# A change to a kernel

A Trainium2 kernel in raw Bass. Each change is traced through the code before it is run; then its result is given, and at the end why.

## The inputs

From the reference program:

~~~python
kernel_name = 'mk_seq_postln_d1_jaxref_r8_7f47a7'
~~~

The reference program's inputs, by name, type and shape:

~~~text
L0_attn_x_BSE: float32 [4, 1024, 128]
L0_attn_w_q: float32 [128, 16, 64]
L0_attn_w_k: float32 [128, 16, 64]
L0_attn_w_v: float32 [128, 16, 64]
L0_attn_w_o: float32 [128, 16, 64]
L0_ffn_W_exp: float32 [128, 512]
L0_ffn_b_exp: float32 [512]
L0_ffn_up_weights: float32 [9, 256, 2, 2]
L0_ffn_up_bias: float32 [512]
L0_ffn_down_weights: float32 [9, 256, 2, 2]
L0_ffn_W_con: float32 [512, 128]
L0_ffn_b_con: float32 [128]
L0_ffn_down_bias: float32 [128]
~~~

## The kernel

This version passes the check below. Parts that the changes do not touch are left out, as marked.

~~~python
from contextlib import ExitStack
import concourse.bass as bass
from concourse import mybir
from concourse.alu_op_type import AluOpType as ALU
ACT = mybir.ActivationFunctionType
F32 = mybir.dt.float32
F32R = mybir.dt.float32r
AX_X = mybir.AxisListType.X
P = 128
B, S, D = 4, 1024, 128
H, K = 16, 64
PAIRS = H // 2
UNITS = B * PAIRS
TILES = S // P
CH = 512
CHUNKS = S // CH
TPC = CH // P
HID = 512
HT = HID // P
STAGES = 9
BLOCK_STAGES = 7
DOWN_LAG = 3
EPS = 1e-5
LOWEST = -3.0e38
STEPS = [(qc, kt) for qc in range(CHUNKS) for kt in range(TPC * (qc + 1))]
NS = len(STEPS)
START = [max(0, kt * P - qc * CH) for qc, kt in STEPS]
DIAG = [kt >= TPC * qc for qc, kt in STEPS]
ND = sum(DIAG)
SUMS = [(2 if START[s] else 1) if STEPS[s][1] == 1 else int(STEPS[s][1] > 1) for s in range(NS)]
NA = sum(SUMS)
PRING = 9
LAST_OF = [max(s for s in range(NS) if STEPS[s][0] == qc) for qc in range(CHUNKS)]
FIRST_OF = [min(s for s in range(NS) if STEPS[s][0] == qc) for qc in range(CHUNKS)]
def diags_until(s):
    return sum(DIAG[:s])
def adds_until(s):
    return sum(SUMS[:s]) if s >= 0 else -sum(SUMS[s:])
def adds_reading(s):
    return adds_until(s + 2 if STEPS[s][1] == 0 else s + 1)
PV_AFTER = {1: [-5, -4, -3, -2, -1], 8: [0, 1, 2, 3], 9: [4, 5, 6]}
PV_LEFT = [s + NS for ss in PV_AFTER.values() for s in ss if s < 0]
assert sorted(s % NS for ss in PV_AFTER.values() for s in ss) == list(range(NS))
MAXES = [("max", ((h, 0, 0), (h, 1, 0))) for h in range(2)]
# ... lines 45 to 49 left out
BETWEEN, BEHIND, LATE = range(3)
FILL = [[[], [], []] for _ in range(NS)]
# ... lines 52 to 62 left out
COMPOSE_AFTER = [4, 5, 9]
RECIP_AFTER = 2
SCALE_AFTER = 6
OUT_AT = ((11, 1), (11, 2))
FILLERS = [(s, place, f) for s in range(NS) for place in range(3) for f in FILL[s][place]]
EARLY = ("proj", 0, 0)
LAST_PROJ = ("proj", 1, 1)
assert sum(f[0] == "max" for _, _, f in FILLERS) == len(MAXES)
STAGE_UNIT = [1 + 5 * n // 3 for n in range(2 * STAGES + 1)]
COMPOSE = {}
# ... lines 73 to 76 left out
assert all(len(ops) == 1 for ops in COMPOSE.values()) and max(unit for unit, _ in COMPOSE) < UNITS
NWORK = 4
LAY_UNITS = TILES // 2
LAY_AT = (8, 2)
EARLY_GROUPS = 2 * (B - 1)
LAST_NORM_AT = (1, 1)
LAST_SCALE = 4
X1_AT = {("x1", g): (UNITS - 1, g + 2 + 4 * (g > 2), 2) for g in range(EARLY_GROUPS)} | {("w2", 0): (UNITS - 1, 11, 2)}
NORMALISE_AT = {t: ((t // TILES + 1) * PAIRS + 3 + t % TILES, 10) for t in range((B - 2) * TILES)}
NORMALISE_AT |= {t: ((B - 1) * PAIRS + 3 + t % TILES // 2, 9 + t % 2) for t in range((B - 2) * TILES, (B - 1) * TILES)}
DEVIATION_AT = {(b + 1) * PAIRS + 2: b for b in range(B - 1)}
OUT_BACK = {0: 1, 1: 2}
W1_SPLIT_AT = (UNITS - 1, 1)
def unit_fillers(u):
    b, n = u // PAIRS, u % PAIRS
    rows = []
    for s, place, f in FILLERS:
        if f[0] == "norm":
            missing = u < 1
        elif f == EARLY:
            missing = u + 2 >= UNITS
        elif f[0] == "v":
            missing = u + 1 >= UNITS
        else:
            missing = u + 1 >= UNITS
        if not missing:
            rows.append(LAST_NORM_AT + (f,) if f[0] == "norm" and u == UNITS - 1 else (s, place, f))
    if u >= 2:
        rows.append(OUT_AT[u % 2] + (("out", u % 2, u - OUT_BACK[u % 2]),))
    rows += [(s, place, f) for f, (unit, s, place) in X1_AT.items() if unit == u]
    if 0 < b < B - 1 and n < LAY_UNITS:
        rows.append(LAY_AT + (("lay", b + 1, n),))
    return sorted(rows, key=lambda row: row[:2])
PREFETCH = [("proj", 0, 0), ("v", 0), ("proj", 1, 0), ("proj", 0, 1), ("v", 1), ("proj", 1, 1)] + MAXES + [("mt",), ("proj", 0, 0)]
# ... lines 111 to 119 left out
LAST_NORM, LAST_OUT = n, n + 1
def fillers_at(u, s, place):
    return [(f, n) for at, p, f, n in SCHEDULE[u] if (at, p) == (s, place)]
NSC = 2
# ... lines 124 to 137 left out
def post_norm_layer(nc, x, w_q, w_k, w_v, w_o, W_exp, b_exp, up_w, up_b, down_w, W_con, b_con, down_b, out):
    ctx = ExitStack()
    with ctx:
        def sb(name, shape, dt=F32):
            return ctx.enter_context(nc.sbuf_tensor(name, shape, dt))
        def sem(name):
            return ctx.enter_context(nc.semaphore(name))
        X = sb("X", [P, B * TILES, D])
        XTH = sb("XTH", [P, 2 * S], F32R)
        XTL = sb("XTL", [P, 2 * S], F32R)
        WQKV = sb("WQKV", [P, 3, H * K])
        WOT = sb("WOT", [P, PAIRS, D])
        OT = sb("OT", [P, 3, CHUNKS, CH])
        QH = sb("QH", [P, 2, 2, S], F32R)
        QL = sb("QL", [P, 2, 2, S], F32R)
        KHL = sb("KHL", [P, 2, 2, S], F32R)
        KH1 = sb("KH1", [P, 2, 2, S], F32R)
        PR = sb("PR", [P, PRING, 2, CH])
        SUM = sb("SUM", [P, 3, 2, CH])
        VLO = sb("VLO", [P, 4, TPC, 2 * K])
        VHI = sb("VHI", [P, 2, TPC, 2 * K])
        WST = sb("WST", [P, 2, 2, P], F32R)
        WSV = sb("WSV", [P, 2, 2 * P], F32R)
        CMASK = sb("CMASK", [P, CH])
        IDN = sb("IDN", [P, P])
        ONES = sb("ONES", [P, K])
        R0 = sb("R0", [P, CH])
        R = sb("R", [P, CHUNKS, CH])
        RCOL = sb("RCOL", [P, 2, 4 * CH // P])
        RROW = nc.dram_tensor("RROW", [2, CHUNKS * CH], F32, kind="Internal").ap()
        MP = sb("MP", [P, 2 * TILES, 2])
        NEGM = sb("NEGM", [P, P])
        NROW = sb("NROW", [2 * TILES, P], F32R)
        MV = sb("MV", [P, B * TILES, 2])
        BS = sb("BS", [P, TPC, 6])
        RSTD = sb("RSTD", [P, B * TILES])
        HALF = sb("HALF", [P, B * TILES])
        W1 = sb("W1", [P, HID])
        SW = sb("SW", [P, 2 * HID])
        W2 = sb("W2", [P, HT, D])
        BC = sb("BC", [P, D])
        BIAS1 = sb("BIAS1", [P, HT])
        ot_flat = OT[:, :, :, :].rearrange("p a q c -> p (a q c)")
        inner_w = [ot_flat[0:HT, st * 2 * P:(st + 1) * 2 * P] for st in range(BLOCK_STAGES)]
        BLOCKS = R[0:HT, 0, 0:P]
        w_raw = PR[:, :, :, :].rearrange("p a h c -> p (a h c)")
# ... lines 184 to 190 left out
        BROW = R0[0:1, :]
        w2t = W2[:, :, :].rearrange("p t d -> p (t d)")
        x1_hi_slots = [T[:, 0, h, c * CH:(c + 1) * CH] for T in (QH, QL) for h in range(2) for c in range(CHUNKS)]
        x1_lo_slots = [T[:, 0, h, c * CH:(c + 1) * CH] for T in (KHL, KH1) for h in range(2) for c in range(CHUNKS)]
        W1H = WST[:, :, :, :].rearrange("p a n c -> p (a n c)")
        W1L = WSV[:, :, :].rearrange("p a c -> p (a c)")
        G = [w_raw[:, i * HT * CH:(i + 1) * HT * CH].rearrange("p (t c) -> p t c", t=HT) for i in range(DOWN_LAG + 1)]
        SC = [ctx.enter_context(nc.psum_tensor(f"SC{i}", [P, CH], F32)) for i in range(NSC)]
        O = [ctx.enter_context(nc.psum_tensor(f"O{i}", [P, CH], F32)) for i in range(2)]
        WORK = [ctx.enter_context(nc.psum_tensor(f"WORK{i}", [P, CH], F32)) for i in range(NWORK)]
        in_x, in_w = [sem("in_x0"), sem("in_x1")], sem("in_w")
        in_exp, in_wo, in_con, in_b, in_bc = sem("in_exp"), sem("in_wo"), sem("in_con"), sem("in_b"), sem("in_bc")
        in_rows, blocks_done, brow_in = sem("in_rows"), sem("blocks_done"), sem("brow_in")
# ... lines 204 to 211 left out
        brow_made, rstd_made, w2_made, w2_copied = sem("brow_made"), sem("rstd_made"), sem("w2_made"), sem("w2_copied")
# ... lines 213 to 221 left out
        scores_ready, exp_done, mask_done = sem("scores_ready"), sem("exp_done"), sem("mask_done")
        pv_done, add_done, o_free = sem("pv_done"), sem("add_done"), sem("o_free")
        h1_added, stats_made = sem("h1_added"), sem("stats_made")
        x1_made, x1t_made, x1t_copied = sem("x1_made"), sem("x1t_made"), sem("x1t_copied")
        x1t_hi, w1_hi, w1_lo = sem("x1t_hi"), sem("w1_hi"), sem("w1_lo")
        hid_ready, gelu_done, y_ready, h2_made = sem("hid_ready"), sem("gelu_done"), sem("y_ready"), sem("h2_made")
        out_made, out_stored = sem("out_made"), sem("out_stored")
        EXP_CREDIT, PV_CREDIT, ADD_CREDIT, O_CREDIT = NSC, PRING, PRING + 2, 2
        LAY = [("x", g) for g in range(2 * CHUNKS)] + [("wo", g) for g in range(CHUNKS)] + [("con", 0)]
        def lays_after(n):
            return [CHUNKS + (n - 8) // 2] if n >= 8 and n % 2 == 0 and CHUNKS + (n - 8) // 2 < len(LAY) else []
        assert CHUNKS + (len(PREFETCH) - 9) // 2 >= len(LAY)
        lay_banks = [SC[0][:, :], SC[1][:, :], O[0][:, :], O[1][:, :]]
        hid_banks = [SC[0][:, :], SC[1][:, :], WORK[(LAST_NORM - 1) % NWORK][:, :],
                     WORK[LAST_NORM % NWORK][:, :]]
        y_banks = [WORK[LAST_OUT % NWORK], WORK[(LAST_OUT + 1) % NWORK]]
        x_tiles = x.rearrange("b (t p) d -> p (b t) d", p=P)
        out_tiles = out.rearrange("b (t p) d -> p (b t) d", p=P)
        def tokens_of(u):
            return u // PAIRS % 2 * S
        def v_units(u):
            return (u + 1, 4, 0) if u % 2 else (u, 2, TPC)
        def values(u, kt):
            return VLO[:, u % 4, kt, :] if kt < TPC else VHI[:, u % 2, kt - TPC, :]
        def keys_of(part, qt):
            lo = part * CH
            return lo, min(CH, (qt + 1) * P - lo)
        def ones_sums(unit, qc):
            return SUM[:, (unit * CHUNKS + qc) % 3, :, :]
        def attended(pair, qc):
            return OT[:, pair % 3, qc, :]
        def prob(unit, s, n=None):
            qc, kt = STEPS[s]
            n = CH - START[s] if n is None else n
            return PR[:, (unit * NS + s) % PRING, :, 0:n]
        block = ctx.enter_context(nc.Block())
        @block.sync
        def _(sp):
            sp.dma_start(X[:, 0:TILES, :], x_tiles[:, 0:TILES, :]).then_inc(in_x[0], 16)
            for n, w in enumerate((w_q, w_k, w_v)):
                sp.dma_start(WQKV[:, n, :], w.rearrange("e h k -> e (h k)")).then_inc(in_w, 16)
            sp.dma_start(BLOCKS, b_exp.rearrange("(a n) -> a n", a=HT)).then_inc(in_b, 16)
            sp.dma_start(up_b_row, up_b.rearrange("(a n) -> a n", a=1)).then_inc(in_b, 16)
            sp.dma_start(W1[:, :], W_exp).then_inc(in_exp, 16)
            def stage_weights(n):
                if n > 0:
                    sp.wait_ge(composed, 3 * n)
                w, st = (up_w, n) if n < STAGES else (down_w, 2 * STAGES - 1 - n)
                src = w[st:st + 1].rearrange("a k i o -> a (k i o)").broadcast_to([P, 2 * HID])
                sp.dma_start(SW[:, :], src).then_inc(stage_in, 16)
# ... lines 272 to 291 left out
            def rows(unit):
                par = unit % 2
                sp.wait_ge(nrow_made, (unit + 1))
                for h in range(2):
                    row = K if h == 0 else 0
                    dst = QL[row:row + 1, par, h, :].rearrange("a (t c) -> a t c", t=TILES)
                    sp.dma_start(dst.bitcast(F32), NROW[h * TILES:(h + 1) * TILES, :].bitcast(F32)).then_inc(m_landed, 16)
            def inverses(unit):
                sp.wait_ge(sums_out, unit + 1)
                sp.dma_start(RCOL[:, 0, :], R0[0:P:P // 4, :].rearrange("a (p e) -> a p e", p=P // 4)).then_inc(sums_landed, 16)
                sp.wait_ge(recip_made, unit + 1)
                sp.wait_ge(o_free, unit * CHUNKS + O_CREDIT)
                sp.dma_start(RROW.rearrange("h (p e) -> (h p) e", p=K), RCOL[:, 1, :]).then_inc(recip_landed, 16)
                sp.wait_ge(recip_landed, unit * 16 + 16)
                for h in range(2):
                    sp.dma_start(R[h * K:(h + 1) * K, :, :].rearrange("p q c -> p (q c)"),
                                 RROW[h:h + 1, :].broadcast_to([K, CHUNKS * CH])).then_inc(inverse_landed, 16)
# ... lines 309 to 325 left out
                    if STAGE_UNIT[n] - 1 == u:
                        stage_weights(n)
            inverses(UNITS - 1)
            sp.wait_ge(m_landed, 32 * UNITS)
            for c in range(CHUNKS):
                sp.wait_ge(dup_landed[c], 64 * UNITS)
            for g in range(B * CHUNKS):
                sp.wait_ge(out_made, (g + 1) * TPC)
                sp.dma_start(out_tiles[:, g * TPC:(g + 1) * TPC, :],
                             X[:, g * TPC:(g + 1) * TPC, :]).then_inc(out_stored, 16)
            sp.wait_ge(out_stored, 16 * B * CHUNKS)
        @block.gpsimd
        def _(pool):
            nc.gpsimd.memset(IDN[:], 0.0).then_inc(pool_self, 1)
            nc.gpsimd.memset(CMASK[:], 0.0).then_inc(pool_self, 1)
            pool.wait_ge(pool_self, 1)
            nc.gpsimd.affine_select(out=IDN[:], in_=IDN[:], compare_op=ALU.not_equal, fill=1.0, base=0,
                                    pattern=[[-1, P]], channel_multiplier=1).then_inc(idn_set, 1)
            pool.wait_ge(pool_self, 2)
            nc.gpsimd.affine_select(out=CMASK[:, CH - P:], in_=CMASK[:, CH - P:], compare_op=ALU.is_ge, fill=LOWEST,
                                    base=0, pattern=[[-1, P]], channel_multiplier=1).then_inc(consts_set, 1)
            nc.gpsimd.memset(ONES[:], 1.0).then_inc(consts_set, 1)
            nc.gpsimd.memset(HALF[:], -0.5).then_inc(half_set, 1)
            pool.wait_ge(half_set, 1)
            nc.gpsimd.memset(KH1[K:P, :, 0, :].bitcast(F32), 1.0).then_inc(ones_rows_set, 1)
            pool.wait_ge(ones_rows_set, 1)
            nc.gpsimd.memset(KH1[0:K, :, 1, :].bitcast(F32), 1.0).then_inc(ones_rows_set, 1)
            pool.wait_ge(ones_rows_set, 2)
            pool.sem_inc(add_done, ADD_CREDIT)
            pool_n = 2
            pool.wait_ge(in_b, 32)
            pool.wait_ge(in_rows, 16 * STAGES)
            for st in range(STAGES):
                y, scratch, w = (BLOCKS, block_scratch, inner_w[st]) if st < BLOCK_STAGES else \
                    (BROW, row_scratch, outer_w[st - BLOCK_STAGES])
                if st == BLOCK_STAGES:
                    pool.sem_inc(blocks_done, 1)
                    pool.wait_ge(brow_in, 16)
                for part in range(3):
                    butterfly_op(nc.gpsimd, y, scratch, w, st, True, part).then_inc(pool_self, 1)
                    pool_n += 1
                    if part > 0:
                        pool.wait_ge(pool_self, pool_n)
            nc.gpsimd.tensor_tensor(BROW[:, :], BROW[:, :], up_b_row, ALU.add).then_inc(brow_made, 1)
            fill = nc.gpsimd.to_reg(0.0)
            def mask(unit, s):
                if not DIAG[s]:
                    return
                pool.wait_ge(exp_done, (unit * (2 * NS) + (2 * s + 2 + EXP_CREDIT)))
                pool.sem_inc(pool_passed, 1)
                tri = prob(unit, s, P)
                nc.gpsimd.affine_select(out=tri, in_=tri, compare_op=ALU.is_ge, fill=fill, base=0,
                                        pattern=[[0, 2], [1, P]], channel_multiplier=-1).then_inc(mask_done, 1)
            def add(unit, s):
                qc, kt = STEPS[s]
                if kt == 0:
                    return
                if DIAG[s]:
                    pool.wait_ge(mask_done, (unit * (ND) + diags_until(s + 1)))
                else:
                    pool.wait_ge(exp_done, (unit * (2 * NS) + (2 * s + 2 + EXP_CREDIT)))
                total = ones_sums(unit, qc)[:, :, START[s]:]
                if kt > 1:
                    pool.wait_ge(add_done, (unit * (NA) + (adds_until(s) + ADD_CREDIT)))
                    nc.gpsimd.tensor_tensor(total, total, prob(unit, s), ALU.add).then_inc(add_done, 1)
                    return
                if unit + qc > 1:
                    pool.wait_ge(sums_out, unit - 1 + qc)
                first = prob(unit, FIRST_OF[qc])
                if START[s]:
                    pool.sem_inc(pool_passed, 1)
                    nc.gpsimd.tensor_copy(ones_sums(unit, qc)[:, :, 0:START[s]], first[:, :, 0:START[s]]).then_inc(add_done, 1)
                nc.gpsimd.tensor_tensor(total, first[:, :, START[s]:], prob(unit, s), ALU.add).then_inc(add_done, 1)
            def compose(n):
                st, part = n // 3, n % 3
                if n == 0:
                    pool.wait_ge(in_exp, 16)
                if n == 3 * STAGES:
                    pool.wait_ge(laid_copied, len(LAY))
                if part == 0:
                    pool.wait_ge(stage_in, 16 * (st + 1))
                if n > 0 and part != 1:
                    pool.wait_ge(composed, n)
                y, stage = (W1[:, :], st) if st < STAGES else (w2t, 2 * STAGES - 1 - st)
                butterfly_op(nc.gpsimd, y, None, SW[:, :], stage, st < STAGES, part).then_inc(composed, 1)
            deviations = [0]
            def deviation(lo, hi):
                rs = RSTD[:, lo:hi]
                nc.gpsimd.tensor_scalar(rs, MV[:, lo:hi, 1], EPS, None, ALU.add).then_inc(eps_added, 1)
                deviations[0] += 1
                pool.wait_ge(eps_added, deviations[0])
                nc.gpsimd.tensor_tensor(rs, rs, HALF[:, 0:hi - lo], ALU.pow).then_inc(rstd_made, 1)
            for u in range(UNITS):
                if u in DEVIATION_AT:
                    b = DEVIATION_AT[u]
                    pool.wait_ge(stats_made, (b + 1) * TILES)
                    deviation(b * TILES, (b + 1) * TILES)
                for s in range(NS):
                    mask(u, s)
                    if s > 0:
                        add(u, s - 1)
                    for n in COMPOSE.get((u, s), []):
                        compose(n)
                add(u, NS - 1)
            pool.wait_ge(stats_made, B * TILES)
            deviation((B - 1) * TILES, B * TILES)
            for g in range(B * CHUNKS):
                pool.wait_ge(x1_made, (g + 1) * TPC)
                pool.wait_ge(stats_made, (B * CHUNKS + g + 1) * TPC)
                deviation(g * TPC, (g + 1) * TPC)
        @block.tensor
        def _(pe):
            def lay(n):
                what, g = LAY[n]
                if what == "x":
                    pe.wait_ge(in_x[g >= CHUNKS], 16)
                    tiles = [X[:, g * TPC + i, :] for i in range(TPC)]
                elif what == "wo":
                    pe.wait_ge(in_wo, 16)
                    tiles = [wo_nat[:, (g * TPC + i) * P:(g * TPC + i + 1) * P] for i in range(TPC)]
                else:
                    pe.wait_ge(in_con, 16)
                    tiles = [wcon_nat[:, i, :] for i in range(HT)]
                if n >= 4:
                    pe.wait_ge(laid_copied, n - 3)
                for i, tile in enumerate(tiles):
                    t = nc.tensor.transpose(lay_banks[n % 4][:, i * P:(i + 1) * P], tile, IDN[:])
                t.then_inc(laid_made, 1)
            pe.wait_ge(idn_set, 1)
            for n in range(CHUNKS):
                lay(n)
            def take_work(at):
                if at >= NWORK:
                    pe.wait_ge(work_free[at % NWORK], at // NWORK)
                return WORK[at % NWORK]
            def evacuated(at):
                pe.wait_ge(work_free[at % NWORK], (at // NWORK + 1))
            def filler(u, f, at):
                w = take_work(at)
                if f[0] == "proj":
                    _, n, c = f
                    unit = u + 1 + (f == EARLY)
                    if f == EARLY:
                        pe.wait_ge(weights_lo, unit + 1)
                    cols = slice(tokens_of(unit) + c * CH, tokens_of(unit) + (c + 1) * CH)
                    nc.tensor.matmul(w[:, :], WST[:, 0, n, :], XTH[:, cols], start=True, stop=False)
                    nc.tensor.matmul(w[:, :], WST[:, 1, n, :], XTH[:, cols], start=False, stop=False)
                    t = nc.tensor.matmul(w[:, :], WST[:, 0, n, :], XTL[:, cols], start=False, stop=True)
                elif f[0] == "v":
                    unit, _, tile = v_units(u)
                    if f[1] == 0:
                        pe.wait_ge(v_weights_lo, unit // 2 + 1)
                    for i in range(2):
                        lo = tokens_of(unit) + (tile + 2 * f[1] + i) * P
                        out = w[:, i * 2 * P:(i + 1) * 2 * P]
                        nc.tensor.matmul(out, XTH[:, lo:lo + P], WSV[:, 0, :], start=True, stop=False)
                        nc.tensor.matmul(out, XTH[:, lo:lo + P], WSV[:, 1, :], start=False, stop=False)
                        t = nc.tensor.matmul(out, XTL[:, lo:lo + P], WSV[:, 0, :], start=False, stop=True)
                elif f[0] == "max":
                    pieces = f[1]
                    unit, nxt = u + 1, (u + 1) % 2
                    for c in range(CHUNKS):
                        if f == MAXES[c * CHUNK0_MAXES]:
                            evacuated(NUMBER[u - (c == 0), ("proj", 0, c)])
                            evacuated(NUMBER[u, ("proj", 1, c)])
                            pe.wait_ge(dup_landed[c], (unit + 1) * 64)
                    at_col = 0
                    for h, qt, part in pieces:
                        lo, n = keys_of(part, qt)
                        t = nc.tensor.matmul(w[:, at_col:at_col + n], QH[:, nxt, h, qt * P:(qt + 1) * P],
                                             KHL[:, nxt, h, lo:lo + n], start=True, stop=True)
                        at_col += n
                elif f[0] == "mt":
                    pe.wait_ge(negm_made, u + 2)
                    t = nc.tensor.transpose(w[:, 0:P], NEGM[:, :], IDN[:])
                elif f[0] == "lay":
                    for i in range(2):
                        t = nc.tensor.transpose(w[:, i * P:(i + 1) * P], X[:, f[1] * TILES + 2 * f[2] + i, :], IDN[:])
                elif f[0] == "out":
                    _, qc, last = f
                    pe.wait_ge(o_free, last * CHUNKS + qc + 1 + O_CREDIT)
                    for k in range(TPC):
                        for pair in (last - 1, last):
                            t = nc.tensor.matmul(w[:, k * P:(k + 1) * P], attended(pair, qc)[:, k * P:(k + 1) * P],
                                                 WOT[:, pair % PAIRS, :], start=pair < last, stop=pair == last)
                elif f[0] == "x1":
                    pe.wait_ge(x1_made, (f[1] + 1) * TPC)
                    for i in range(TPC):
                        t = nc.tensor.transpose(w[:, i * P:(i + 1) * P], X[:, f[1] * TPC + i, :], IDN[:])
                elif f[0] == "w2":
                    pe.wait_ge(composed, 6 * STAGES)
                    for i in range(HT):
                        t = nc.tensor.transpose(w[:, i * P:(i + 1) * P], w2t[:, i * P:(i + 1) * P], IDN[:])
                else:
                    norm(w, u - 1)
                    return
                t.then_inc(work_ready, 1)
            def norm(w, unit):
                pe.wait_ge(add_done, (unit + 1) * NA + ADD_CREDIT)
                M = P // 4
                for h in range(2):
                    for qc in range(CHUNKS):
                        at_row = (h * CHUNKS + qc) * M
                        t = nc.tensor.matmul(w[at_row:at_row + M, :], ONES[:, 0:M], ones_sums(unit, qc)[:, h, :],
                                             start=True, stop=True)
                t.then_inc(work_ready, 1)
# ... lines 532 to 547 left out
            def fill(u, s, place):
                for f, n in fillers_at(u, s, place):
                    filler(u, f, n)
            def pv(unit, s):
                qc, kt = STEPS[s]
                n = CH - START[s]
                if kt == 0:
                    pe.wait_ge(o_free, (unit * (CHUNKS) + (qc + 1)))
                if DIAG[s]:
                    pe.wait_ge(mask_done, (unit * (ND) + diags_until(s + 1)))
                else:
                    pe.wait_ge(exp_done, (unit * (2 * NS) + (2 * s + 2 + EXP_CREDIT)))
                p = prob(unit, s)
                for h in range(2):
                    t = nc.tensor.matmul(O[qc][h * K:(h + 1) * K, START[s]:], values(unit, kt)[:, h * K:(h + 1) * K],
                                         p[:, h, :], start=kt == 0, stop=s == LAST_OF[qc])
                t.then_inc(pv_done, 1)
            def window(u):
                for s in range(NS):
                    scores(u, s)
                    fill(u, s, BEHIND)
                    for ps in PV_AFTER.get(s, []):
                        if ps >= 0:
                            pv(u, ps)
                        elif u > 0:
                            pv(u - 1, NS + ps)
                    fill(u, s, LATE)
# ... lines 575 to 580 left out
            pe.wait_ge(brow_made, 1)
            pe.wait_ge(laid_copied, len(LAY) - 3)
            for i in range(HT):
                t = nc.tensor.matmul(lay_banks[len(LAY) % 4][:, i:i + 1], BROW[:, i * P:(i + 1) * P], ONES[0:1, 0:1],
                                     start=True, stop=True)
            t.then_inc(laid_made, 1)
            pe.wait_ge(ones_rows_set, 2)
            pe.wait_ge(laid_copied, len(LAY) + 1)
            for u in range(UNITS):
                window(u)
            for s in PV_LEFT:
                pv(UNITS - 1, s)
            norm(take_work(LAST_NORM), UNITS - 1)
            pe.wait_ge(exp_done, UNITS * 2 * NS + EXP_CREDIT)
            def transpose_x1(g):
                for i in range(TPC):
                    pe.wait_ge(x1_made, g * TPC + i + 1)
                    t = nc.tensor.transpose(O[g % 2][:, i * P:(i + 1) * P], X[:, g * TPC + i, :], IDN[:])
                t.then_inc(x1t_made, 1)
            def up(g):
                pe.wait_ge(x1t_copied, g + 1)
                pe.wait_ge(w1_lo, 1)
                for t_ in range(HT):
                    if g == 0 and t_ >= 2:
                        evacuated(LAST_NORM - 3 + t_)
                    if g > 0:
                        pe.wait_ge(gelu_done, (g - 1) * HT + t_ + 1)
                    rows = slice(t_ * P, (t_ + 1) * P)
                    nc.tensor.matmul(hid_banks[t_], W1H[:, rows], x1_hi_slots[g], start=True, stop=False)
                    nc.tensor.matmul(hid_banks[t_], W1L[:, rows], x1_hi_slots[g], start=False, stop=False)
                    nc.tensor.matmul(hid_banks[t_], W1H[:, rows], x1_lo_slots[g], start=False,
                                     stop=True).then_inc(hid_ready, 1)
            def down(g):
                pe.wait_ge(gelu_done, (g + 1) * HT)
                if g < 2:
                    evacuated(LAST_OUT + g)
                    evacuated(NUMBER[UNITS - 1, ("w2", 0)])
                else:
                    pe.wait_ge(h2_made, g - 1)
                for i in range(TPC):
                    for t_ in range(HT):
                        t = nc.tensor.matmul(y_banks[g % 2][:, i * P:(i + 1) * P], G[g % (DOWN_LAG + 1)][:, t_, i * P:(i + 1) * P],
                                             W2[:, t_, :], start=t_ == 0, stop=t_ == HT - 1)
                t.then_inc(y_ready, 1)
            for g in range(DOWN_LAG):
                up(g)
            for qc in range(CHUNKS):
                filler(UNITS + qc, ("out", qc, UNITS - 1), LAST_OUT + qc)
            for g in range(DOWN_LAG, B * CHUNKS):
                up(g)
                down(g - DOWN_LAG)
# ... lines 632 to 636 left out
        def _(act):
            def hi(dst, src):
                return nc.scalar.activation(dst, src, ACT.Copy)
            def stage_weights(unit):
                col = unit % PAIRS * P
                hi(WST[:, 0, :, :], WQKV[:, 0:2, col:col + P]).then_inc(weights_hi, 1)
            def stage_v_weights(unit):
                col = unit % PAIRS * P
                hi(WSV[:, 0, :], WQKV[:, 2, col:col + 2 * P]).then_inc(v_weights_hi, 1)
            nc.scalar.preload_act_table_set("natural_log_exp_and_others")
            def lay(n):
                act.wait_ge(laid_made, n + 1)
                hi(XTH[:, n * CH:(n + 1) * CH], lay_banks[n % 4]).then_inc(xt_hi, 1)
            for n in range(CHUNKS):
                lay(n)
            act.wait_ge(in_w, 48)
            stage_weights(0)
            stage_v_weights(0)
            def evacuate(u, f, at):
# ... lines 656 to 662 left out
                if f[0] == "proj":
# ... lines 664 to 666 left out
                    T = QH if n == 0 else KHL
                    hi(T[0:K, nxt, 0, cols], w[0:K, :])
                    hi(T[K:P, nxt, 1, cols], w[K:P, :]).then_inc(qk_hi, 1)
                elif f[0] == "v":
# ... lines 671 to 673 left out
                    V = VHI if tile else VLO
# ... lines 675 to 684 left out
            def exp(unit, s, h):
                qc, kt = STEPS[s]
                n, use = CH - START[s], 2 * s + h
                act.wait_ge(scores_ready, (unit * (2 * NS) + (use + 1)))
                if h == 0:
                    before, back = (s - PRING, 0) if s >= PRING else (s - PRING + NS, -NA)
                    act.wait_ge(pv_done, (unit * (NS) + (s + 1 - PRING + PV_CREDIT)))
                    act.wait_ge(add_done, (unit * (NA) + (adds_reading(before) + back + ADD_CREDIT)))
                nc.scalar.activation(prob(unit, s)[:, h, :], SC[use % NSC][:, 0:n], ACT.Exp,
                                     scale=K ** -0.5).then_inc(exp_done, 1)
            def staged(u, f):
                if f == LAST_PROJ:
                    stage_weights(u + 2)
                if f == ("v", 1) and u % 2 == 0 and u + 2 < UNITS:
                    stage_v_weights(u + 2)
            act.wait_ge(rows_set, 1)
            for n, f in enumerate(PREFETCH):
                evacuate(-2 if n == 0 else -1, f, n)
# ... lines 703 to 706 left out
            for u in range(UNITS):
                for s in range(NS):
                    exp(u, s, 0)
                    if (u, s) == W1_SPLIT_AT:
                        act.wait_ge(composed, 3 * STAGES)
                        hi(W1H, W1[:, :]).then_inc(w1_hi, 1)
                    for place in range(3):
# ... lines 714 to 720 left out
            for g in range(B * CHUNKS):
                for t_ in range(HT):
                    act.wait_ge(hid_ready, g * HT + t_ + 1)
                    if t_ == 0 and g > DOWN_LAG:
                        act.wait_ge(y_ready, g - DOWN_LAG)
                    nc.scalar.activation(G[g % (DOWN_LAG + 1)][:, t_, :], hid_banks[t_], ACT.Gelu,
                                         bias=BIAS1[:, t_:t_ + 1]).then_inc(gelu_done, 1)
                n = g - (EARLY_GROUPS - 2)
                if 0 <= n < B * CHUNKS - EARLY_GROUPS:
                    act.wait_ge(x1t_made, n + 1)
                    hi(x1_hi_slots[EARLY_GROUPS + n], O[(EARLY_GROUPS + n) % 2][:, :]).then_inc(x1t_hi, 1)
        @block.vector
        def _(dve):
            links = [0]
            def link(op):
                links[0] += 1
                op.then_inc(dve_self, 1)
                dve.wait_ge(dve_self, links[0])
            def lo(dst, src, hi_part):
                return nc.vector.tensor_tensor(dst, src, hi_part.bitcast(F32), ALU.subtract)
            nc.vector.memset(QL[K:P, :, 0, :].bitcast(F32), 0.0)
            nc.vector.memset(QL[0:K, :, 1, :].bitcast(F32), 0.0)
            nc.vector.memset(NEGM[:], 0.0)
            nc.vector.memset(MP[:], LOWEST).then_inc(rows_set, 1)
            def lay(n):
                what, g = LAY[n]
                bank = lay_banks[n % 4]
                if what == "x":
                    dve.wait_ge(xt_hi, n + 1)
                    op = lo(XTL[:, g * CH:(g + 1) * CH], bank, XTH[:, g * CH:(g + 1) * CH])
                else:
                    dve.wait_ge(laid_made, n + 1)
                    if what == "wo":
                        op = nc.vector.tensor_copy(WOT[:, g * TPC:(g + 1) * TPC, :],
                                                   bank.rearrange("p (t d) -> p t d", t=TPC))
                    else:
                        op = nc.vector.tensor_copy(w2t, bank)
                op.then_inc(laid_copied, 1)
# ... lines 759 to 761 left out
            def stage_low(unit):
                col = unit % PAIRS * P
                dve.wait_ge(weights_hi, unit + 1)
                lo(WST[:, 1, :, :], WQKV[:, 0:2, col:col + P], WST[:, 0, :, :]).then_inc(weights_lo, 1)
            def stage_v_low(unit):
                col = unit % PAIRS * P
                dve.wait_ge(v_weights_hi, unit // 2 + 1)
                lo(WSV[:, 1, :], WQKV[:, 2, col:col + 2 * P], WSV[:, 0, :]).then_inc(v_weights_lo, 1)
# ... lines 770 to 773 left out
            def consume(u, f, at):
# ... lines 775 to 842 left out
                elif f[0] == "w2":
                    dve.wait_ge(work_ready, at + 1)
                    nc.vector.tensor_copy(w2t, w[:, :]).then_inc(free, 1)
            def add_bc(g):
                xs = X[:, g * TPC:(g + 1) * TPC, :]
                bc = BC[:, :].rearrange("p (a d) -> p a d", a=1).broadcast_to([P, TPC, D])
                link(nc.vector.tensor_tensor(xs, xs, bc, ALU.add))
            def normalise_tile(t, done):
                nc.vector.tensor_scalar(X[:, t, :], X[:, t, :], MV[:, t, 0:1], RSTD[:, t:t + 1],
                                        ALU.subtract, ALU.mult).then_inc(done, 1)
            def normalise(g, done):
                for t in range(g * TPC, (g + 1) * TPC):
                    normalise_tile(t, done)
            def recip(unit):
                dve.wait_ge(sums_landed, unit * 16 + 32)
                nc.vector.reciprocal(RCOL[:, 1, :], RCOL[:, 0, :]).then_inc(recip_made, 1)
            def scale(unit):
                dve.wait_ge(inverse_landed, unit * 32 + 32)
                for qc in range(CHUNKS):
                    nc.vector.tensor_tensor(attended(unit, qc), O[qc][:, :], R[:, qc, :], ALU.mult).then_inc(o_free, 1)
            def window(u):
                for s in range(NS):
                    if (u, s) == W1_SPLIT_AT:
                        dve.wait_ge(w1_hi, 1)
                        lo(W1L, W1[:, :], W1H).then_inc(w1_lo, 1)
                    for at, _, f, n in SCHEDULE[u]:
                        if at != s:
                            continue
                        if f[0] != "v" and f[0] != "norm":
                            consume(u, f, n)
                        if f == MAXES[0] and u + 2 < UNITS:
                            stage_low(u + 2)
                        if f == MAXES[6] and u % 2 == 0 and u + 2 < UNITS:
                            stage_v_low(u + 2)
                    if s == RECIP_AFTER and u > 0:
                        recip(u - 1)
                    if s == (SCALE_AFTER if u < UNITS - 1 else LAST_SCALE) and u > 0:
                        scale(u - 1)
                    for t, when in NORMALISE_AT.items():
                        if when == (u, s):
                            dve.wait_ge(rstd_made, t // TILES + 1)
                            normalise_tile(t, x1_made)
            dve.wait_ge(consts_set, 1)
# ... lines 886 to 892 left out
            dve.wait_ge(in_bc, 32)
            nc.vector.tensor_tensor(BC[:, :], BC[:, :], down_row, ALU.add).then_inc(bc_made, 1)
            dve.wait_ge(laid_made, len(LAY) + 1)
            nc.vector.tensor_copy(BIAS1[:, :], lay_banks[len(LAY) % 4][:, 0:HT]).then_inc(laid_copied, 1)
            def copy_x1t(g):
                dve.wait_ge(x1t_hi, g + 1)
                lo(x1_lo_slots[g], O[g % 2][:, :], x1_hi_slots[g]).then_inc(x1t_copied, 1)
                add_bc(g)
            dve.wait_ge(bc_made, 1)
            for u in range(UNITS):
                window(u)
            recip(UNITS - 1)
            scale(UNITS - 1)
            for qc in range(CHUNKS):
                consume(UNITS + qc, ("out", qc, UNITS - 1), LAST_OUT + qc)
            def residual(g):
                dve.wait_ge(y_ready, g + 1)
                xs = X[:, g * TPC:(g + 1) * TPC, :]
                nc.vector.tensor_tensor(xs, y_banks[g % 2][:, :].rearrange("p (t d) -> p t d", t=TPC), xs,
                                        ALU.add).then_inc(h2_made, 1)
                dve.wait_ge(h2_made, g + 1)
                for i in range(TPC):
                    nc.vector.bn_stats(BS[:, i, :], X[:, g * TPC + i, :]).then_inc(h1_added, 1)
                dve.wait_ge(h1_added, (B * CHUNKS + g + 1) * TPC)
                for i in range(TPC):
                    nc.vector.bn_aggr(MV[:, g * TPC + i, :], BS[:, i, :]).then_inc(stats_made, 1)
            def result(g):
                dve.wait_ge(rstd_made, B + g + 1)
                normalise(g, out_made)
            dve.wait_ge(rstd_made, B)
            for g in range(EARLY_GROUPS, B * CHUNKS):
                normalise(g, x1_made)
            for g in range(B * CHUNKS):
                residual(g)
                if g > 0:
                    result(g - 1)
                if 2 <= g < B * CHUNKS - EARLY_GROUPS + 2:
                    copy_x1t(g + EARLY_GROUPS - 2)
            result(B * CHUNKS - 1)
_INS = ["L0_attn_x_BSE", "L0_attn_w_q", "L0_attn_w_k", "L0_attn_w_v", "L0_attn_w_o", "L0_ffn_W_exp", "L0_ffn_b_exp",
        "L0_ffn_up_weights", "L0_ffn_up_bias", "L0_ffn_down_weights", "L0_ffn_W_con", "L0_ffn_b_con",
        "L0_ffn_down_bias"]
_OUTS = [((B, S, D), "float32")]
def kernel(**inputs):
    import numpy as _np
# ... lines 938 to 942 left out
    for name in _INS:
        a = _np.ascontiguousarray(inputs[name])
        arrays[f"in_{name}_dram"] = a
        args.append(nc.dram_tensor(f"in_{name}_dram", a.shape, _mybir.dt.from_np(a.dtype), kind="ExternalInput").ap())
    for i, (shape, dtype) in enumerate(_OUTS):
        dt = _mybir.dt.from_np(_np.dtype(dtype))
        args.append(nc.dram_tensor(f"out_{i}_dram", shape, dt, kind="ExternalOutput").ap())
# ... lines 950 to 954 left out
~~~

## The check

Each version is built for the chip and then run in the instruction-level simulator with its race detector on. The run must end, and the outputs must be finite and agree with the reference within bounds. A version can fail by a data race, a semaphore race, a deadlock, NaN or inf, wrong values, a read of memory that it has not written, or a refusal by the build. The simulator fills memory that was never written with NaN and refuses most reads of bytes that still belong to an earlier tile. The race detector takes semaphore waits and drains, with what follows from them, as order. Queue order serves between TensorE's matmuls and transposes, except in the row-tile case below; on another engine it does not order a compute instruction's write after an earlier compute instruction's read, whatever the distance. It also counts as data races, when nothing orders them, two engines on one PSUM bank and 32-partition quadrant, reads included; two matmuls from different row tiles of one tiling mode into one bank and quadrant; and two Pool instructions in which different Q7 cores both read or both write the same 16 partitions, the cores being counted from each operand's start partition. A wait on an engine's compute instruction covers its earlier compute instructions. Most reads of SBUF or PSUM bytes last written under another tensor's name are refused, padding included.

## Change 1, to the kernel above

~~~diff
--- before.py
+++ after.py
@@ -19,7 +19,7 @@
 HT = HID // P
 STAGES = 9
 BLOCK_STAGES = 7
-DOWN_LAG = 3
+DOWN_LAG = 4
 EPS = 1e-5
 LOWEST = -3.0e38
 STEPS = [(qc, kt) for qc in range(CHUNKS) for kt in range(TPC * (qc + 1))]
@@ -80,13 +80,16 @@
 LAY_AT = (8, 2)
 EARLY_GROUPS = 2 * (B - 1)
 LAST_NORM_AT = (1, 1)
-LAST_SCALE = 4
+LAST_RECIP, LAST_SCALE = 1, 3
+FFN_PIECES = [(g * TPC, (g + 1) * TPC) for g in range(B * CHUNKS - 1)]
+FFN_PIECES += [(B * TILES - TPC, B * TILES - 2), (B * TILES - 2, B * TILES)]
+ACT_RESULTS = 3
 X1_AT = {("x1", g): (UNITS - 1, g + 2 + 4 * (g > 2), 2) for g in range(EARLY_GROUPS)} | {("w2", 0): (UNITS - 1, 11, 2)}
 NORMALISE_AT = {t: ((t // TILES + 1) * PAIRS + 3 + t % TILES, 10) for t in range((B - 2) * TILES)}
 NORMALISE_AT |= {t: ((B - 1) * PAIRS + 3 + t % TILES // 2, 9 + t % 2) for t in range((B - 2) * TILES, (B - 1) * TILES)}
 DEVIATION_AT = {(b + 1) * PAIRS + 2: b for b in range(B - 1)}
 OUT_BACK = {0: 1, 1: 2}
-W1_SPLIT_AT = (UNITS - 1, 1)
+W1_SPLIT_AT = (UNITS - 1, 8)
 def unit_fillers(u):
     b, n = u // PAIRS, u % PAIRS
     rows = []
@@ -172,6 +175,7 @@
         BS = sb("BS", [P, TPC, 6])
         RSTD = sb("RSTD", [P, B * TILES])
         HALF = sb("HALF", [P, B * TILES])
+        SHIFT = sb("SHIFT", [P, B * TILES])
         W1 = sb("W1", [P, HID])
         SW = sb("SW", [P, 2 * HID])
         W2 = sb("W2", [P, HT, D])
@@ -194,7 +198,9 @@
         x1_lo_slots = [T[:, 0, h, c * CH:(c + 1) * CH] for T in (KHL, KH1) for h in range(2) for c in range(CHUNKS)]
         W1H = WST[:, :, :, :].rearrange("p a n c -> p (a n c)")
         W1L = WSV[:, :, :].rearrange("p a c -> p (a c)")
-        G = [w_raw[:, i * HT * CH:(i + 1) * HT * CH].rearrange("p (t c) -> p t c", t=HT) for i in range(DOWN_LAG + 1)]
+        wqkv_flat = WQKV[:, :, :].rearrange("p n c -> p (n c)")
+        G = [rows[:, i * HT * CH:(i + 1) * HT * CH].rearrange("p (t c) -> p t c", t=HT)
+             for rows, i in [(w_raw, i) for i in range(DOWN_LAG)] + [(wqkv_flat, 0)]]
         SC = [ctx.enter_context(nc.psum_tensor(f"SC{i}", [P, CH], F32)) for i in range(NSC)]
         O = [ctx.enter_context(nc.psum_tensor(f"O{i}", [P, CH], F32)) for i in range(2)]
         WORK = [ctx.enter_context(nc.psum_tensor(f"WORK{i}", [P, CH], F32)) for i in range(NWORK)]
@@ -225,7 +231,8 @@
         x1_made, x1t_made, x1t_copied = sem("x1_made"), sem("x1t_made"), sem("x1t_copied")
         x1t_hi, w1_hi, w1_lo = sem("x1t_hi"), sem("w1_hi"), sem("w1_lo")
         hid_ready, gelu_done, y_ready, h2_made = sem("hid_ready"), sem("gelu_done"), sem("y_ready"), sem("h2_made")
-        out_made, out_stored = sem("out_made"), sem("out_stored")
+        out_made, act_out_made, out_stored = sem("out_made"), sem("act_out_made"), sem("out_stored")
+        shift_mult, shift_made = sem("shift_mult"), sem("shift_made")
         EXP_CREDIT, PV_CREDIT, ADD_CREDIT, O_CREDIT = NSC, PRING, PRING + 2, 2
         LAY = [("x", g) for g in range(2 * CHUNKS)] + [("wo", g) for g in range(CHUNKS)] + [("con", 0)]
         def lays_after(n):
@@ -329,11 +336,13 @@
             sp.wait_ge(m_landed, 32 * UNITS)
             for c in range(CHUNKS):
                 sp.wait_ge(dup_landed[c], 64 * UNITS)
-            for g in range(B * CHUNKS):
-                sp.wait_ge(out_made, (g + 1) * TPC)
-                sp.dma_start(out_tiles[:, g * TPC:(g + 1) * TPC, :],
-                             X[:, g * TPC:(g + 1) * TPC, :]).then_inc(out_stored, 16)
-            sp.wait_ge(out_stored, 16 * B * CHUNKS)
+            for n, (first, end) in enumerate(FFN_PIECES):
+                if n < ACT_RESULTS:
+                    sp.wait_ge(out_made, end)
+                else:
+                    sp.wait_ge(act_out_made, end - FFN_PIECES[ACT_RESULTS][0])
+                sp.dma_start(out_tiles[:, first:end, :], X[:, first:end, :]).then_inc(out_stored, 16)
+            sp.wait_ge(out_stored, 16 * len(FFN_PIECES))
         @block.gpsimd
         def _(pool):
             nc.gpsimd.memset(IDN[:], 0.0).then_inc(pool_self, 1)
@@ -429,10 +438,17 @@
                 add(u, NS - 1)
             pool.wait_ge(stats_made, B * TILES)
             deviation((B - 1) * TILES, B * TILES)
-            for g in range(B * CHUNKS):
-                pool.wait_ge(x1_made, (g + 1) * TPC)
-                pool.wait_ge(stats_made, (B * CHUNKS + g + 1) * TPC)
-                deviation(g * TPC, (g + 1) * TPC)
+            for n, (first, end) in enumerate(FFN_PIECES):
+                pool.wait_ge(x1_made, min(end, B * TILES))
+                pool.wait_ge(stats_made, B * TILES + end)
+                deviation(first, end)
+                if n >= ACT_RESULTS:
+                    pool.wait_ge(rstd_made, B + n + 1)
+                    nc.gpsimd.tensor_tensor(SHIFT[:, first:end], MV[:, first:end, 0], RSTD[:, first:end],
+                                            ALU.mult).then_inc(shift_mult, 1)
+                    pool.wait_ge(shift_mult, n - ACT_RESULTS + 1)
+                    nc.gpsimd.tensor_scalar(SHIFT[:, first:end], SHIFT[:, first:end], -1.0, None,
+                                            ALU.mult).then_inc(shift_made, 1)
         @block.tensor
         def _(pe):
             def lay(n):
@@ -590,17 +606,15 @@
                 window(u)
             for s in PV_LEFT:
                 pv(UNITS - 1, s)
-            norm(take_work(LAST_NORM), UNITS - 1)
-            pe.wait_ge(exp_done, UNITS * 2 * NS + EXP_CREDIT)
             def transpose_x1(g):
                 for i in range(TPC):
                     pe.wait_ge(x1_made, g * TPC + i + 1)
                     t = nc.tensor.transpose(O[g % 2][:, i * P:(i + 1) * P], X[:, g * TPC + i, :], IDN[:])
                 t.then_inc(x1t_made, 1)
-            def up(g):
+            def up(g, tiles=range(HT)):
                 pe.wait_ge(x1t_copied, g + 1)
                 pe.wait_ge(w1_lo, 1)
-                for t_ in range(HT):
+                for t_ in tiles:
                     if g == 0 and t_ >= 2:
                         evacuated(LAST_NORM - 3 + t_)
                     if g > 0:
@@ -621,8 +635,13 @@
                     for t_ in range(HT):
                         t = nc.tensor.matmul(y_banks[g % 2][:, i * P:(i + 1) * P], G[g % (DOWN_LAG + 1)][:, t_, i * P:(i + 1) * P],
                                              W2[:, t_, :], start=t_ == 0, stop=t_ == HT - 1)
-                t.then_inc(y_ready, 1)
-            for g in range(DOWN_LAG):
+                    if any(end == g * TPC + i + 1 for _, end in FFN_PIECES):
+                        t.then_inc(y_ready, 1)
+            pe.wait_ge(exp_done, UNITS * 2 * NS + EXP_CREDIT)
+            up(0, range(2))
+            norm(take_work(LAST_NORM), UNITS - 1)
+            up(0, range(2, HT))
+            for g in range(1, DOWN_LAG):
                 up(g)
             for qc in range(CHUNKS):
                 filler(UNITS + qc, ("out", qc, UNITS - 1), LAST_OUT + qc)
@@ -729,6 +748,11 @@
                 if 0 <= n < B * CHUNKS - EARLY_GROUPS:
                     act.wait_ge(x1t_made, n + 1)
                     hi(x1_hi_slots[EARLY_GROUPS + n], O[(EARLY_GROUPS + n) % 2][:, :]).then_inc(x1t_hi, 1)
+            for n in range(ACT_RESULTS, len(FFN_PIECES)):
+                act.wait_ge(shift_made, n - ACT_RESULTS + 1)
+                for t in range(*FFN_PIECES[n]):
+                    nc.scalar.activation(X[:, t, :], X[:, t, :], ACT.Identity, scale=RSTD[:, t:t + 1],
+                                         bias=SHIFT[:, t:t + 1]).then_inc(act_out_made, 1)
         @block.vector
         def _(dve):
             links = [0]
@@ -874,7 +898,7 @@
                             stage_low(u + 2)
                         if f == MAXES[6] and u % 2 == 0 and u + 2 < UNITS:
                             stage_v_low(u + 2)
-                    if s == RECIP_AFTER and u > 0:
+                    if s == (RECIP_AFTER if u < UNITS - 1 else LAST_RECIP) and u > 0:
                         recip(u - 1)
                     if s == (SCALE_AFTER if u < UNITS - 1 else LAST_SCALE) and u > 0:
                         scale(u - 1)
@@ -905,30 +929,31 @@
             scale(UNITS - 1)
             for qc in range(CHUNKS):
                 consume(UNITS + qc, ("out", qc, UNITS - 1), LAST_OUT + qc)
-            def residual(g):
-                dve.wait_ge(y_ready, g + 1)
-                xs = X[:, g * TPC:(g + 1) * TPC, :]
-                nc.vector.tensor_tensor(xs, y_banks[g % 2][:, :].rearrange("p (t d) -> p t d", t=TPC), xs,
-                                        ALU.add).then_inc(h2_made, 1)
-                dve.wait_ge(h2_made, g + 1)
-                for i in range(TPC):
-                    nc.vector.bn_stats(BS[:, i, :], X[:, g * TPC + i, :]).then_inc(h1_added, 1)
-                dve.wait_ge(h1_added, (B * CHUNKS + g + 1) * TPC)
-                for i in range(TPC):
-                    nc.vector.bn_aggr(MV[:, g * TPC + i, :], BS[:, i, :]).then_inc(stats_made, 1)
-            def result(g):
-                dve.wait_ge(rstd_made, B + g + 1)
-                normalise(g, out_made)
+            def residual(n):
+                first, end = FFN_PIECES[n]
+                g, at = first // TPC, first % TPC * P
+                dve.wait_ge(y_ready, n + 1)
+                xs = X[:, first:end, :]
+                y = y_banks[g % 2][:, at:at + (end - first) * P].rearrange("p (t d) -> p t d", t=end - first)
+                nc.vector.tensor_tensor(xs, y, xs, ALU.add).then_inc(h2_made, 1)
+                dve.wait_ge(h2_made, n + 1)
+                for t in range(first, end):
+                    nc.vector.bn_stats(BS[:, t % TPC, :], X[:, t, :]).then_inc(h1_added, 1)
+                dve.wait_ge(h1_added, B * TILES + end)
+                for t in range(first, end):
+                    nc.vector.bn_aggr(MV[:, t, :], BS[:, t % TPC, :]).then_inc(stats_made, 1)
+            def result(n):
+                dve.wait_ge(rstd_made, B + n + 1)
+                normalise(n, out_made)
             dve.wait_ge(rstd_made, B)
             for g in range(EARLY_GROUPS, B * CHUNKS):
                 normalise(g, x1_made)
-            for g in range(B * CHUNKS):
-                residual(g)
-                if g > 0:
-                    result(g - 1)
-                if 2 <= g < B * CHUNKS - EARLY_GROUPS + 2:
-                    copy_x1t(g + EARLY_GROUPS - 2)
-            result(B * CHUNKS - 1)
+            for n in range(len(FFN_PIECES)):
+                residual(n)
+                if 0 < n <= ACT_RESULTS:
+                    result(n - 1)
+                if n + EARLY_GROUPS < B * CHUNKS:
+                    copy_x1t(n + EARLY_GROUPS)
 _INS = ["L0_attn_x_BSE", "L0_attn_w_q", "L0_attn_w_k", "L0_attn_w_v", "L0_attn_w_o", "L0_ffn_W_exp", "L0_ffn_b_exp",
         "L0_ffn_up_weights", "L0_ffn_up_bias", "L0_ffn_down_weights", "L0_ffn_W_con", "L0_ffn_b_con",
         "L0_ffn_down_bias"]
~~~

### Trace

1. Hunks in order.
   - `DOWN_LAG` goes from 3 to 4.
   - `LAST_RECIP, LAST_SCALE = 1, 3`, `FFN_PIECES` and `ACT_RESULTS = 3` are set, and `W1_SPLIT_AT` moves to (31, 8).
   - A new SBUF tensor `SHIFT` is [128, 32] fp32.
   - `G` gets a fifth slot in `WQKV`.
   - New semaphores are `act_out_made`, `shift_mult` and `shift_made`.
   - SP stores by piece.
   - Pool computes deviations by piece, plus `SHIFT` for n >= 3.
   - PE's last `norm` moves between the two halves of `up(0)`, and `y_ready` is raised inside `down`'s i loop.
   - ACT gains the last results.
   - DVE uses `LAST_RECIP`, and `residual` and `result` run by piece.

2. Constants. `B * CHUNKS` is 8 and TPC is 4. `FFN_PIECES` is (0,4), (4,8), ..., (24,28), (28,30), (30,32), which makes nine pieces. Pieces 0 to 2 are finished by DVE and 3 to 8 by ACT.

3. Do five `G` slots fit and rotate? Each takes HT*CH = 2048 floats. `w_raw` has 9*2*512 = 9216, and four slots use 8192. `wqkv_flat` has 3072, and one slot uses 2048. ACT writes slot g % 5 after `act.wait_ge(y_ready, g - DOWN_LAG)` for g > 4. At g=5 it needs 1, so down(0) has finished slot 0. At g=7 it needs 3, so down(2) has finished slot 2. Groups 0 to 6 raise `y_ready` once each, so these values keep their meaning.

4. Who still reads `WQKV` when gelu(4) writes it? ACT's last staging reads precede exps of unit 31. PE waits `exp_done` for all units before up(0), and ACT waits `hid_ready` from up(4), so a wait lies between that read and the write even on one engine. DVE's `stage_low` reads precede its `w1_lo`, for which `up` waits. Both readers are ordered.

5. Can the moved `norm` deadlock? up(0, range(2)) needs `x1t_copied` 1 and `w1_lo`, both produced by DVE in window 31, and writes SC0 and SC1 only. Neither producer needs the last norm. Then `norm` takes its WORK bank, and tiles 2 and 3 wait for LAST_NORM-1 and LAST_NORM to be evacuated. ACT's evacuation of the last norm is in lines left out, and nothing printed makes it depend on a gelu. No cycle appears.

6. `W1_SPLIT_AT` at (31, 8): ACT splits after exp(31, 8, 0), and DVE waits `w1_hi` at the start of s=8. ACT's exp needs its own step's scores, and PVs and adds from earlier steps, none behind DVE's s=8 work in printed code. WST and WSV feed projections only up to unit 30. This place shows no hang.

7. Does the earlier scale read O before the last PV of unit 30? PE issues those PVs at s=1 of unit 31. The x1 fillers at (31,2,2) and (31,3,2) come after them on PE and are consumed on DVE by s=3, ahead of `scale(u - 1)`. The body of consume is left out, but its data comes from those transposes, so a wait on them covers the earlier PVs. recip(30) at s=1 waits `sums_landed`, fed by norm at (31,1,1). That norm needs pool adds of unit 30 and no later DVE action. SP's order around it is partly left out.

8. Pool and ACT tail. For n=3, pool waits `stats_made` 32+16=48, computes RSTD, waits `rstd_made` 4+3+1=8, multiplies, waits `shift_mult` 1, negates and raises `shift_made` 1. ACT computes x*RSTD - mean*RSTD in place on X[:, 12:16], with both [P,1] operands in SBUF. Its X input was written before DVE's `stats_made`, which pool awaited. SP waits `act_out_made` 16-12=4 for n=3 and 32-12=20 for n=8, and ACT makes exactly 20 increments. Each DVE piece waits `h2_made` n+1 on its own add, which also covers the previous piece's reads of `BS`. Rewritten RSTD is preceded by pool's `x1_made` wait. These counts agree.

9. Copies of groups 6 and 7: copy_x1t(6) follows residual(0), and copy_x1t(7) follows residual(1) and result(0). ACT makes `x1t_hi` for them after gelu(4) and gelu(5), where gelu(5) needs `y_ready` 1. Then up(6) needs `x1t_copied` 7. The sequence progresses. The calls to transpose_x1 are in lines left out (632 to 636 or nearby), so they cannot be checked.

10. `y_ready` in `down(g)`: `if any(end == g * TPC + i + 1 ...)`. For g=0 only end 4 matches, at i=3. For g=3 only end 16 matches, at i=3. For g=7 the ends 30 and 32 match, at i=1 and i=3, raising `y_ready` to 8 and then 9.

11. What does DVE do at `y_ready` 8? Piece 7 is (28, 30): g=7, at=0, and it reads `y_banks[1][:, 0:256]` over 128 partitions once `dve.wait_ge(y_ready, 8)` passes. PE, after the i=1 matmul, goes straight to i=2 and i=3, writing `y_banks[g % 2][:, i * P:(i + 1) * P]`, which is columns 256 to 511 of the same tensor. Is that the same bank? WORK tensors are [P, 512] fp32, 2 KiB per partition, exactly one bank.

12. Does anything order the two? The only waits in down(7) are at its start: `gelu_done` 32 and `h2_made` 6. No wait lies between i=1 and i=2, and h2_made 8 is never awaited by PE. From the other side, `y_ready` 8 covers matmuls through i=1 only. So eight later matmuls (two i, four t_) are unordered with DVE's `tensor_tensor` read, in all four quadrants of that bank. The Trainium skill's PSUM page says disjoint columns in one bank and quadrant still collide, with a PE write against a VectorE read among the measured pairs. In the old code, the increment came after i=3, so the bank was quiet when read. This suspicion stays open as a real fault.

13. Same question for the other groups: pieces 0 to 6 wait for a whole group, and PE's next `down` goes to the other y bank, returning only after `h2_made` g-1 (down(7) needs residual(5)). Those are ordered. Piece 8 waits for 9, after all writes.

14. Weighing: slots, counts, the ACT results and the moved norm hold on the printed lines. The half-group release of group 7 lets DVE read a bank that PE is still writing, with no wait between them on any schedule. The forecast is a data race reported as a PSUM bank conflict on `y_banks[1]`, between down(7) at i=2 or 3 and residual(7).

Verdict before the run: it fails with a data race (chance of passing: 4 in 100).

### Result

The version failed with a data race.

~~~text
PsumBankConflict: PSUM bank conflict (core 0): DVE READ(WORK2) and the earlier PE WRITE(WORK2) both use PSUM bank 6, partitions 0-31, and nothing orders them: the earlier instruction is PE instruction #4564 and engine DVE is only synchronized with PE instructions through #4556.
Prior Instruction I-10157 :  PE Matmult out=[dt.float32@WORK2_set+384:[[512, 128], [1, 128]]] in=[dt.float32@W2_set+384:[[512, 128], [1, 128]], dt.float32@PR_set+6016:[[9216, 128], [1, 128]]] start_tensor_calc=False stop_tensor_calc=True tile_size=(128, 128) tile_position=(0, 0)  update:S[y_ready]++1
Current Instruction I-16050 : DVE TensorTensor wait:S[y_ready]>=8 out=[dt.float32@X_set+3584:[[4096, 128], [1, 256]]] in=[dt.float32@WORK2_set:[[512, 128], [1, 256]], dt.float32@X_set+3584:[[4096, 128], [1, 256]]] op=AluOpType.add  update:S[h2_made]++1
~~~

## Trying a fix

Step 12 found this fault. The DVE read is residual piece 7, released by `y_ready` 8. The PE write is WORK2 columns 384 to 511, so `down(7)` at i=3. PE #4556 is the i=1 release, and #4564, eight matmuls later, is the last t_ of i=3. The second half needs an idle bank.

~~~diff
--- before.py
+++ after.py
@@ -243,4 +243,6 @@
                      WORK[LAST_NORM % NWORK][:, :]]
         y_banks = [WORK[LAST_OUT % NWORK], WORK[(LAST_OUT + 1) % NWORK]]
+        def y_bank(tile):
+            return SC[0] if tile >= FFN_PIECES[-1][0] else y_banks[tile // TPC % 2]
         x_tiles = x.rearrange("b (t p) d -> p (b t) d", p=P)
         out_tiles = out.rearrange("b (t p) d -> p (b t) d", p=P)
@@ -634,5 +636,5 @@
                 for i in range(TPC):
                     for t_ in range(HT):
-                        t = nc.tensor.matmul(y_banks[g % 2][:, i * P:(i + 1) * P], G[g % (DOWN_LAG + 1)][:, t_, i * P:(i + 1) * P],
+                        t = nc.tensor.matmul(y_bank(g * TPC + i)[:, i * P:(i + 1) * P], G[g % (DOWN_LAG + 1)][:, t_, i * P:(i + 1) * P],
                                              W2[:, t_, :], start=t_ == 0, stop=t_ == HT - 1)
                     if any(end == g * TPC + i + 1 for _, end in FFN_PIECES):
@@ -932,8 +934,8 @@
             def residual(n):
                 first, end = FFN_PIECES[n]
-                g, at = first // TPC, first % TPC * P
+                at = first % TPC * P
                 dve.wait_ge(y_ready, n + 1)
                 xs = X[:, first:end, :]
-                y = y_banks[g % 2][:, at:at + (end - first) * P].rearrange("p (t d) -> p t d", t=end - first)
+                y = y_bank(first)[:, at:at + (end - first) * P].rearrange("p (t d) -> p t d", t=end - first)
                 nc.vector.tensor_tensor(xs, y, xs, ALU.add).then_inc(h2_made, 1)
                 dve.wait_ge(h2_made, n + 1)
~~~

Tiles 30 and 31 now go to SC0, while DVE reads tiles 28 and 29 from WORK2. `down(7)` waits `gelu_done` 32, so ACT has finished its last read of SC0, and `up(7)` made the last printed PE write there. Piece 8 reads SC0 only after `y_ready` 9. No count or space changes. The remaining risk is a left-out late use of SC0 or a fault in the ACT tail, which looks sound. Chance of passing: 90 in 100.

The patched version passed the check.

The pass confirms that the three hunks together remove the conflict, and that for the checker the uses of SC0, those in left-out lines included, are ordered; it was not run on a chip. The patch cures the fault: the two halves of group 7 sit in different banks. It adds no wait and gives up no part of the change. Raising `y_ready` for both pieces after i=3 would also mend it, but would lose the overlap within group 7.

## Why change 1 failed

The deciding rule is in the check's rules and in the Trainium skill's PSUM page: two engines in one bank and quadrant conflict even at disjoint columns. Before the change `y_ready` rose only after i=3, so the bank was quiet when DVE read it. That page measures a TensorE write against a VectorE read as an error with wrong data when they overlap, so a chip would be harmed too whenever the two meet in time; not run there.

The trace in hindsight. The forecast was right: steps 10 to 12 hold, and the message confirms them. Steps 5, 7 and 9 leaned in part on left-out lines: ACT's evacuation of the last norm, the body of `consume`, SP's order, and the calls to `transpose_x1`. The patched version keeps the five `G` slots, the moved `norm`, the `W1_SPLIT_AT` move and the ACT results, so its pass settles those doubts for the checker, though not for a chip.

To carry over. When a change releases part of a PSUM tile to a reader earlier, check whether the producer still writes other columns of the same bank and quadrant after the new increment; disjoint columns do not separate the two engines.
